# A change to a kernel

A Trainium2 kernel in raw Bass. Each change is traced through the code before it is run; then its result is given, and at the end why.

## The inputs

From the reference program:

~~~python
kernel_name = 'mk_macaron_d1_jaxref_r8_f661d2'
_drawn_inputs = setup_inputs
def setup_inputs(seed: int=0):
    np.random.seed(seed)
    _w = jnp.asarray
    def _L0_attn_setup():
        import jax, jax.numpy as jnp
        import numpy as np
        W_SEG = 256
        R = 4
        H = 16
        key = jax.random.key(seed)
        k0, k1, k2 = jax.random.split(key, 3)
        B, S, Hid = (2, 1024, 128)
        X = jax.random.normal(k0, (B, S, Hid), dtype=jnp.float32)
        Wq = jax.random.normal(k1, (Hid, Hid), dtype=jnp.float32) * 0.02
        bq = jnp.zeros((Hid,), jnp.float32)
        Wkv = jax.random.normal(k2, (Hid, 2 * Hid), dtype=jnp.float32) * 0.02
        bkv = jnp.zeros((2 * Hid,), jnp.float32)
        return {'X': X, 'Wq': Wq, 'bq': bq, 'Wkv': Wkv, 'bkv': bkv}
    _L0_attn_in = _L0_attn_setup()
    def _L0_ffn_setup():
        import jax, jax.numpy as jnp
        import numpy as np
        B, S, D, H, E = (4, 256, 128, 512, 8)
        key = jax.random.key(seed)
        ks = jax.random.split(key, 8)
        s_d = 1.0 / np.sqrt(D)
        s_h = 1.0 / np.sqrt(H)
        return {'x': jax.random.normal(ks[0], (B, S, D), dtype=jnp.float32), 'gate_w': jax.random.uniform(ks[1], (E, D), jnp.float32, -s_d, s_d), 'gate_b': jax.random.uniform(ks[2], (E,), jnp.float32, -s_d, s_d), 'w1': jax.random.uniform(ks[3], (E, H, D), jnp.float32, -s_d, s_d), 'b1': jax.random.uniform(ks[4], (E, H), jnp.float32, -s_d, s_d), 'w2': jax.random.uniform(ks[5], (E, D, H), jnp.float32, -s_h, s_h), 'b2': jax.random.uniform(ks[6], (E, D), jnp.float32, -s_h, s_h)}
    _L0_ffn_in = _L0_ffn_setup()
    _d = {'L0_attn_X': _L0_attn_in['X'], 'L0_attn_Wq': _L0_attn_in['Wq'], 'L0_attn_bq': _L0_attn_in['bq'], 'L0_attn_Wkv': _L0_attn_in['Wkv'], 'L0_attn_bkv': _L0_attn_in['bkv'], 'L0_ffn_gate_w': _L0_ffn_in['gate_w'], 'L0_ffn_gate_b': _L0_ffn_in['gate_b'], 'L0_ffn_w1': _L0_ffn_in['w1'], 'L0_ffn_b1': _L0_ffn_in['b1'], 'L0_ffn_w2': _L0_ffn_in['w2'], 'L0_ffn_b2': _L0_ffn_in['b2']}
    _x0 = _d['L0_attn_X']
    _d['L0_attn_X'] = jax.random.normal(jax.random.fold_in(jax.random.key(seed), 1), (32, 256, 128), dtype=_x0.dtype)
    del _x0
    return _d
def setup_inputs(seed=0):
    import zlib
    import numpy as np
    out = dict(_drawn_inputs(seed))
    spreads = {'L0_attn_bq': (0.0, 0.8), 'L0_attn_bkv': (0.0, 0.1)}
    factors = {'L0_attn_Wq': 8.0, 'L0_attn_Wkv': 2.919}
    for name, (base, spread) in spreads.items():
        noise = np.random.default_rng([zlib.crc32(name.encode()), seed]).standard_normal(out[name].shape)
        drawn = base * np.exp(spread * noise) if base else spread * noise
        out[name] = jnp.asarray(drawn.astype(out[name].dtype))
    for name, factor in factors.items():
        out[name] = (out[name] * factor).astype(out[name].dtype)
    return out
~~~

## The kernel

This version passes the check below. Parts that the changes do not touch are left out, as marked.

~~~python
from contextlib import ExitStack
import numpy as np
import concourse.bass as bass
from concourse import mybir
ALU = mybir.AluOpType
ACT = mybir.ActivationFunctionType
AX = mybir.AxisListType
ENGINE = mybir.EngineType
F32 = mybir.dt.float32
BF16 = mybir.dt.bfloat16
I32 = mybir.dt.int32
U32 = mybir.dt.uint32
P = 128
HEADS, HEAD_DIM, R = 16, 8, 4
CLASS_HEADS = HEADS // R
CLASS_CH = CLASS_HEADS * HEAD_DIM
ROWS = CLASS_HEADS // 2
PAIR = 2 * (HEAD_DIM + 1)
TOKENS_MAX = 8192
REGION = TOKENS_MAX // P + 1
SLOTS_MAX = 40
C_IDENT, C_TRI, C_IOTA, C_LOWER, C_HEAD, C_SLOT, C_REGION, C_EXPERT, C_END = (
# ... lines 23 to 36 left out
def macaron_kernel(nc, x, w_qkv, b_qkv, gate_w, gate_b, w1, b1, w2, b2, consts, out):
    TOKENS, D = x.shape
    E = gate_w.shape[1]
    HID = w1.shape[2]
    HC = HID // P
    CHUNKS = TOKENS // (P * R)
    TILES = TOKENS // P
    groups = {(0, 0): (0, 2), (0, 1): (2, 3), (0, 2): (5, 3), (0, 3): (8, 4), (0, 4): (12, 4),
              (1, 0): (0, 4), (1, 1): (4, 4), (1, 2): (8, 4), (1, 3): (12, 4)}
    phases = list(groups)
    phase_no = {k: i for i, k in enumerate(phases)}
    LAST = {0: 4, 1: 3}
# ... lines 49 to 53 left out
    for f in range(2):
        at = 0
        for g in range(1, LAST[f] + 1):
# ... lines 57 to 59 left out
            at = end
# ... lines 61 to 64 left out
    C_MEAN, C_RSTD, C_TOKEN = D, D + 1, D + 7
    STATS = 6
# ... lines 67 to 70 left out
    WEIGHT_SLOTS = 6
# ... lines 72 to 74 left out
    HIDDEN = 3
    SEQ = P // 2
    EPS = 1e-5
    SCALE = float(1.0 / np.sqrt(HEAD_DIM))
    QKV = 3 * CLASS_CH
    QKVG = QKV + E
    TG_MAX = max(chunks for _, chunks in groups.values()) * R
    sorted_rows = nc.dram_tensor("sorted_rows", ((1 + E * REGION) * P, W), F32, kind="Internal").ap()
    sorted_tiles = sorted_rows.rearrange("(n p) w -> n p w", p=P)
# ... lines 84 to 97 stand in the diff
    stream_no = {step: n for n, step in enumerate(stream)}
    def stream_bank(n):
        return n % 2 if stream[n][0] == "ffn0" else 0
    UNDER_WAY = 3
    pool_order = []
    for f in range(2):
        early = [("rows", (f, g), t) for g in range(LAST[f]) for t in range(groups[f, g][1] * R)]
        final = [("rows", (f, LAST[f]), t) for t in range(groups[f, LAST[f]][1] * R)]
        outs = [("out", f, i) for i in range(WORK)]
        ahead = (0, 14)[f]
        pool_order += early + outs[:ahead] + final + outs[ahead:]
    pool_no = {item: q for q, item in enumerate(pool_order)}
    def tiles_ahead_of(q):
# ... lines 111 to 120 stand in the diff
    DEVIATIONS_TILE = 68
    def number(f, i):
        return f * WORK + i
# ... lines 124 to 135 left out
    with ExitStack() as ctx:
        def sb(name, shape, dt=F32):
            return ctx.enter_context(nc.sbuf_tensor(name, shape, dt))
        def sem(name):
            return ctx.enter_context(nc.semaphore(name))
        bank = [ctx.enter_context(nc.psum_tensor(f"bank{i}", [P, 512], F32)) for i in range(2)]
        classes = ctx.enter_context(nc.psum_tensor("classes", [P, R, 512], F32))
        bank += [classes[:, r, :] for r in range(R)]
        bank += [ctx.enter_context(nc.psum_tensor(f"bank{i}", [P, 512], F32)) for i in range(6, 8)]
        cst = sb("cst", [P, C_END])
        ident = cst[:, C_IDENT:C_IDENT + P]
        expert_iota = cst[:, C_IOTA:C_IOTA + E]
        lower = cst[:, C_LOWER:C_LOWER + (E + 1) * E].rearrange("p (i e) -> p i e", e=E)
        head_mask = cst[:, C_HEAD:C_HEAD + CLASS_HEADS]
        slot_iota = cst[:, C_SLOT:C_SLOT + SLOTS_MAX]
        region_row = cst[:, C_REGION:C_REGION + E]
        expert_no = cst[:, C_EXPERT:C_EXPERT + 2 * E]
        tri = sb("tri", [P, P], BF16)
# ... lines 154 to 160 stand in the diff
        gate_b_sb = sb("gate_b_sb", [P, E])
        wqkv_sb = sb("wqkv_sb", [P, R, QKV])
        bqkv_sb = sb("bqkv_sb", [P, R, QKV])
# ... lines 164 to 174 left out
        stats_sb = sb("stats_sb", [P, CHUNKS * R, STATS])
        stats = {"ffn0": stats_sb[:], "attn": x_sb[:, :, D:D + STATS], "ffn1": stats_sb[:]}
        rstd_a = sb("rstd_a", [P, CHUNKS * R])
        mean = x_sb[:, :, C_MEAN]
        rstd = {"attn": rstd_a[:], "ffn0": x_sb[:, :, C_RSTD], "ffn1": x_sb[:, :, C_RSTD]}
        diff = sb("diff", [P, TN_MAX])
# ... lines 181 to 190 stand in the diff
        att_T = sb("att_T", [P, P])
        logits = sb("logits", [P, TG_MAX, E])
        top = sb("top", [P, TG_MAX])
# ... lines 194 to 204 left out
        before = sb("before", [P, 2 * E + 1])
# ... lines 206 to 232 left out
        inv_sum = sb("inv_sum", [P, R * CLASS_HEADS])
        attended = sb("attended", [P, 2, R * CLASS_HEADS, HEAD_DIM])
        consts_loaded, weights_loaded = sem("consts_loaded"), sem("weights_loaded")
# ... lines 236 to 242 stand in the diff
        qk_bias_loaded, k_bias_ready = sem("qk_bias_loaded"), sem("k_bias_ready")
        att_T_done, att_T_copied = sem("att_T_done"), sem("att_T_copied")
        numbered = sem("numbered")
# ... lines 246 to 254 stand in the diff
        routed, tabled = sem("routed"), sem("tabled")
        landed = [sem(f"landed{s}") for s in range(UNDER_WAY)]
        pads_stored = sem("pads_stored")
        rows_loaded = [sem(f"rows_loaded{q}") for q in range(QUADS)]
        w_staged = sem("w_staged")
        x_staged, xT_done, xT_copied = sem("x_staged"), sem("xT_done"), sem("xT_copied")
        h_done, relu_done = sem("h_done"), sem("relu_done")
        y_done, residual_ready, y_ready = sem("y_done"), sem("residual_ready"), sem("y_ready")
        y_summed = sem("y_summed")
        qkv_done, qkv_scaled, v_ready = sem("qkv_done"), sem("qkv_scaled"), sem("v_ready")
        qkT_done, q_ready, k_ready = sem("qkT_done"), sem("q_ready"), sem("k_ready")
        scores_done, shifted, exp_done = sem("scores_done"), sem("shifted"), sem("exp_done")
        probsT_done, probsT_copied = sem("probsT_done"), sem("probsT_copied")
        ctx_done, ctx_used, x2_ready = sem("ctx_done"), sem("ctx_used"), sem("x2_ready")
        block = ctx.enter_context(nc.Block())
        qkT = bank[2][:, 256:256 + 2 * P]
        def logits_bank(k):
            if k[0] == 0:
                return (bank[2], bank[3], bank[2], bank[4][:, 256:512], bank[3])[k[1]]
            return bank[3][:, 256:512]
        def ranks_of(k):
            n = (groups[k][1] * R + 1) * E
            if k[0] == 0:
                return (bank[6], bank[7], bank[6], bank[7][:, 256:512], bank[3][:, 256:512])[k[1]][:, 0:n]
            if k[1] == LAST[1]:
                return bank[3][:, 0:n]
            return bank[4][:, 256:256 + n]
        def wait_landed(eng, q):
            for m in range(max(q - UNDER_WAY + 1, 0), q + 1):
                eng.wait_ge(landed[m % UNDER_WAY], 16 * (m // UNDER_WAY + 1))
        def load4(eng, which, table, i, top):
            _, values = nc.values_load_multi_w_load_instructions(
                table[0:1, i:i + QUAD], engines=(which,), min_val=0, max_val=top,
                skip_runtime_bounds_check_because="list_tiles makes them, within the tables for any routing")
            return values
        @block.sync
        def _(sp):
            def load_chunk(c):
                sp.dma_start(x_sb[:, c * R:(c + 1) * R, 0:D], x_chunks[:, c]).then_inc(x_loaded[c], 16)
# ... lines 294 to 315 left out
            def load_rows(f, i, n):
# ... lines 317 to 319 left out
                at = load4(sp, ENGINE.SP, tile_of[f], i, E * REGION)
# ... lines 321 to 325 left out
            def store_pads(f):
                sp.wait_ge(tabled, list_no[f, LAST[f]] + 1)
                for i in range(0, E, QUAD):
                    at = load4(sp, ENGINE.SP, pad_row[f], i, (1 + (E - 1) * REGION) * P + TOKENS)
                    for j in range(QUAD):
                        sp.dma_start(sorted_rows[bass.ds(at[j], P), :], filler[:]).then_inc(pads_stored, 16)
            for f in range(2):
                for g in range(1, LAST[f] + 1):
# ... lines 334 to 336 left out
                    wait_landed(sp, pool_no["rows", (f, g), groups[f, g][1] * R - 1])
# ... lines 338 to 345 left out
                if f == 0:
                    for lo, hi, tiles in ((0, WHOLE, SETTLED), (WHOLE, CHUNKS, WORK)):
                        wait_landed(sp, pool_no["out", 0, tiles - 1])
                        for c in range(lo, hi):
                            sp.dma_start(x_sb[:, c * R:(c + 1) * R, 0:OUT_W],
                                         x1_chunks[:, c]).then_inc(x_loaded[c], 16)
            wait_landed(sp, pool_no["out", 1, WORK - 1])
        @block.gpsimd
# ... lines 354 to 360 stand in the diff
            nc.gpsimd.memset(filler[:, 0:C_TOKEN], 0.0).then_inc(fillers_made, 1)
            nc.gpsimd.iota(filler_no, [[0, 1]], base=NOBODY, channel_multiplier=0).then_inc(fillers_made, 1)
            nc.gpsimd.memset(gate_by_class[:], 0.0).then_inc(blocks_cleared, 1)
            nc.gpsimd.memset(v_pairs[:], 0.0).then_inc(blocks_cleared, 1)
            pool.wait_ge(blocks_cleared, 2)
            for h in range(2):
                s = slice(h * SEQ, (h + 1) * SEQ)
                at = h * (HEAD_DIM + 1) + HEAD_DIM
# ... lines 369 to 373 left out
            def add_attended(c):
                pool.wait_ge(ctx_used, c + 1)
                chunk = x_sb[:, c * R:(c + 1) * R, :]
                theirs = bass.AP(chunk.tensor, chunk.offset,
# ... lines 378 to 436 stand in the diff
                if item[0] == "rows":
                    _, k, t = item
                    if t == 0:
                        pool.wait_ge(routed, phase_no[k] + 1)
                    if q >= UNDER_WAY:
                        pool.wait_ge(landed[q % UNDER_WAY], 16 * (q // UNDER_WAY))
                    pool.indirect_dma_start(
                        out=sorted_rows, out_offset=bass.IndirectOffsetOnAxis(ap=rows[k][:, t:t + 1], axis=0),
                        in_=x_sb[:, groups[k][0] * R + t, :], in_offset=None).then_inc(landed[q % UNDER_WAY], 16)
                else:
                    _, f, i = item
# ... lines 448 to 450 left out
                    pool.indirect_dma_start(
                        out=(x1, out)[f], out_offset=bass.IndirectOffsetOnAxis(ap=tile_no[:, s, :], axis=0),
                        in_=y_rows[:, s, 0:(OUT_W, D)[f]], in_offset=None, bounds_check=TOKENS - 1,
                        oob_is_err=False).then_inc(landed[q % UNDER_WAY], 16)
        @block.scalar
        def _(act):
# ... lines 457 to 470 stand in the diff
                nc.scalar.activation(xc_T[:, n % 2, :, :], bank[stream_bank(n)][:, :], ACT.Copy).then_inc(xc_copied, 1)
            def experts(f):
                def relu(i):
                    n = number(f, i)
                    act.wait_ge(h_done, n + 1)
                    for c in range(HC):
                        last = nc.scalar.activation(hT[:, n % HIDDEN, c, :], bank[n % HIDDEN][:, c * P:(c + 1) * P],
                                                    ACT.Relu,
                                                    bias=stage_w[:, n % WEIGHT_SLOTS, HID + c:HID + c + 1])
                    last.then_inc(relu_done, 1)
# ... lines 481 to 495 left out
                for i in range(WORK):
# ... lines 497 to 499 left out
                    if (f, i) == (0, DEVIATIONS_TILE + 1):
                        deviation(("attn", 0))
            def attention_step(j):
                if 0 <= j + 2 < CHUNKS:
                    n = j + 2
# ... lines 505 to 514 stand in the diff
                                             .rearrange("p (s n) -> p s n", s=3), ACT.Copy,
                                             scale=rstd_a[:, i:i + 1])
                    nc.scalar.activation(raw_x1[:, n * R:(n + 1) * R, :],
                                         bank[1][:, 0:R * QKVG].rearrange("p (r n) -> p r n", r=R)[:, :, QKV:QKVG],
                                         ACT.Copy).then_inc(qkv_scaled, 1)
                if j + 3 < CHUNKS:
                    copy_chunk("attn", j + 3)
# ... lines 522 to 526 left out
                if 0 <= j + 2 < CHUNKS:
# ... lines 528 to 530 left out
                    nc.scalar.activation(q_T[:], qkT[:, 0:P], ACT.Identity, bias=qk_bias[:, 0:1]).then_inc(q_ready, 1)
                    for h in range(CLASS_HEADS):
# ... lines 533 to 545 stand in the diff
                    if c == min(at + chunks - (at == 0), CHUNKS - 1):
                        deviation(("ffn0", at))
# ... lines 548 to 550 left out
            copy_chunk("attn", 0)
# ... lines 552 to 556 left out
        def _(dve):
            count = [0]
            def done(ins):
                count[0] += 1
                return ins.then_inc(v_done, 1)
            def own():
                dve.wait_ge(v_done, count[0])
# ... lines 564 to 566 left out
            def centre_gate():
                dve.wait_ge(gate_mean_done, 1)
                nc.vector.tensor_tensor(gate_c[:], gate_sb[:], bank[4][:, 0:E], ALU.subtract).then_inc(gate_centred, 1)
                done(nc.vector.tensor_copy(gate_mean[:], bank[4][:, 0:E]))
            def centre_qkv():
                dve.wait_ge(qkv_means_done, 1)
                dve.wait_ge(gate_centred, 1)
                nc.vector.tensor_tensor(wqkv_c[:, :, 0:QKV], wqkv_sb[:],
                                        bank[5][:, 0:R * QKV].rearrange("p (r n) -> p r n", r=R),
                                        ALU.subtract).then_inc(centred, 1)
                nc.vector.tensor_copy(wqkv_c[:, :, QKV:QKVG],
                                      gate_c[:].unsqueeze(1).to_broadcast([P, R, E])).then_inc(centred, 1)
            def gate_for_attention():
# ... lines 580 to 582 left out
                for r in range(R):
                    s = slice(r * CLASS_CH, (r + 1) * CLASS_CH)
                    nc.vector.tensor_tensor(gate_by_class[s, r, :], gate_rows[s, :], gate_mean[s, :],
                                            ALU.subtract).then_inc(gate_ready, 1)
            def bias_by_head():
                dve.wait_ge(qk_bias_loaded, 16 * R * 2)
                nc.vector.tensor_scalar(k_bias[:], head_mask, qk_bias[:, 1:2], None, ALU.mult).then_inc(k_bias_ready, 1)
# ... lines 590 to 592 left out
            def variance(step):
                use, at = step
                n = norms[step] * R
                t = slice(at * R, at * R + n)
                own()
                some = stats[use][:, t]
                me, mo = some[:, :, 1], some[:, :, 4]
                done(nc.vector.tensor_tensor(diff[:, 0:n], me, mo, ALU.subtract))
                done(nc.vector.tensor_tensor(m2[:, 0:n], some[:, :, 2], some[:, :, 5], ALU.add))
                own()
                done(nc.vector.scalar_tensor_tensor(out=square[:, 0:n], in0=diff[:, 0:n], scalar=0.25,
                                                    in1=diff[:, 0:n], op0=ALU.mult, op1=ALU.mult))
                if use != "attn":
                    done(nc.vector.scalar_tensor_tensor(out=mean[:, t], in0=diff[:, 0:n], scalar=0.5, in1=mo,
# ... lines 607 to 621 stand in the diff
                return ap.unsqueeze(2).to_broadcast([P, ap.shape[1], w])
            def logits_of(k):
                n = groups[k][1] * R
                return logits_bank(k)[:, 0:n * E].rearrange("p (t e) -> p t e", e=E)
# ... lines 626 to 633 stand in the diff
                dve.sem_inc(logits_taken, 1)
            def pick(k):
                at, chunks = groups[k]
# ... lines 637 to 656 stand in the diff
                done(nc.vector.tensor_tensor(hit[:, some], logits[:, some], per_token(top[:, some]), ALU.is_ge))
                yield
                own()
                done(nc.vector.tensor_tensor(hit[:, some], hit[:, some], per_expert(expert_iota, n), ALU.mult))
                yield
                own()
                done(nc.vector.tensor_reduce(first[:, some], hit[:, some], AX.X, ALU.min))
                yield
                own()
                if phase_no[k]:
                    dve.wait_ge(ranks_done, phase_no[k])
                nc.vector.tensor_tensor(onehot[:, some], per_expert(expert_iota, n), per_token(first[:, some]),
                                        ALU.is_equal).then_inc(onehot_ready, 1)
                yield
            def place_rows(k):
# ... lines 672 to 674 left out
                dve.wait_ge(ranks_done, phase_no[k] + 1)
# ... lines 676 to 687 left out
                nc.vector.tensor_copy(rows[k][:], rows_f[:, t]).then_inc(routed, 1)
                yield
            def list_tiles(k):
# ... lines 691 to 763 left out
            def some(steps, n):
# ... lines 765 to 769 left out
            def experts(f, chores):
# ... lines 771 to 803 left out
                def take_moments(i):
                    n, s = number(f, i), ring(f, i)
                    dve.wait_ge(y_summed, n + 1)
                    nc.vector.bn_stats(y_rows[:, s, D:OUT_W], y_rows[:, s, 0:D]).then_inc(y_ready, 1)
# ... lines 808 to 828 left out
            def attention_step(j):
                if 0 <= j - 1 < CHUNKS:
# ... lines 831 to 836 left out
                    got = bank[6][:, 0:R * ROWS * PAIR].rearrange("p (w d) -> p w d", d=HEAD_DIM + 1)
                    done(nc.vector.reciprocal(inv_sum[:], got[:, :, HEAD_DIM]))
                    own()
                    nc.vector.tensor_tensor(mine, got[:, :, 0:HEAD_DIM],
                                            inv_sum[:].unsqueeze(2).to_broadcast([P, R * CLASS_HEADS, HEAD_DIM]),
                                            ALU.mult).then_inc(ctx_used, 1)
# ... lines 843 to 848 stand in the diff
                for g in range(LAST[1]):
# ... lines 850 to 858 stand in the diff
                    m = row_max[:, 8 * s:8 * s + 8].rearrange("p (r h) -> p r h", r=2)
                    done(nc.vector.tensor_reduce(m, sc, AX.X, ALU.max))
                    own()
                    nc.vector.tensor_tensor(
                        probs[:, n % 2, 2 * s:2 * s + 2, :].rearrange("p r (h q) -> p r h q", q=SEQ), sc,
                        m.unsqueeze(3).to_broadcast([P, 2, CLASS_HEADS, SEQ]), ALU.subtract).then_inc(shifted, 1)
# ... lines 865 to 868 left out
                if 0 <= j + 2 < CHUNKS:
                    n = j + 2
                    dve.wait_ge(qkv_scaled, n + 1)
                    for b in range(2):
                        s = slice(b * SEQ, (b + 1) * SEQ)
                        for h in range(2):
# ... lines 875 to 877 left out
                            last = nc.vector.tensor_tensor(
                                v_pairs[h * SEQ:(h + 1) * SEQ, n % V_SLOTS, :, :, b, col:col + HEAD_DIM],
                                pair(qkv[:, 2, :, :]), pair(bqkv_sb[:, :, 2 * CLASS_CH:]), ALU.add)
                    last.then_inc(v_ready, 1)
                if 0 <= j - 1 < CHUNKS:
                    dve.wait_ge(att_T_done, j)
                    nc.vector.tensor_copy(att_T[:], bank[0][:, 0:P]).then_inc(att_T_copied, 1)
                if placing:
                    whole(placing)
            def first_moments(lo, hi):
                for c in range(lo, hi):
                    dve.wait_ge(x_loaded[c], 16)
                    moments("ffn0", c)
            dve.wait_ge(numbered, 2)
            first_moments(0, 1)
            centre_gate()
# ... lines 894 to 945 stand in the diff
            bias_by_head()
            dve.wait_ge(blocks_cleared, 2 + 2 * V_SLOTS)
            for j in STEPS:
# ... lines 949 to 965 stand in the diff
        def _(pe):
            def transpose_chunk(use, c):
                n = stream_no[use, c]
                pe.wait_ge(x_loaded[c], 16 if use == "ffn0" else 32)
                depth = 2 if use == "ffn0" else 1
# ... lines 971 to 974 left out
                for r in range(R):
                    last = nc.tensor.transpose(bank[stream_bank(n)][:, r * P:(r + 1) * P], x_sb[:, c * R + r, 0:D],
                                               ident)
                last.then_inc(xc_done, 1)
            def gate(c):
# ... lines 980 to 982 left out
                for r in range(R):
                    t = (c - groups[k][0]) * R + r
                    last = nc.tensor.matmul(logits_bank(k)[:, t * E:(t + 1) * E], xc_T[:, n % 2, r, :], gate_c[:],
                                            start=True, stop=True)
                last.then_inc(logits_done, 1)
            def gate_attended(c):
                k = next(k for k in phases if k[0] == 1 and groups[k][0] <= c < sum(groups[k]))
                at = (c - groups[k][0]) * R * E
# ... lines 991 to 996 left out
            def rank(k):
                n = groups[k][1] * R
                at = ranks_of(k)
                pe.wait_ge(onehot_ready, phase_no[k] + 1)
                for t in range(n):
                    later = at[:, (t + 1) * E:(n + 1) * E].rearrange("p (t e) -> p t e", e=E)
                    last = nc.tensor.matmul(later, ones[:], onehot[:, t:t + 1, :].to_broadcast([P, n - t, E]),
                                            start=(t == 0), stop=(t == n - 1), skip_group_check=True)
                    if t == 0:
                        nc.tensor.matmul(at[:, 0:n * E], tri[:], onehot[:, 0:n].rearrange("p t e -> p (t e)"),
                                         start=False, stop=False, skip_group_check=True)
                last.then_inc(ranks_done, 1)
            def experts(f, chores):
# ... lines 1010 to 1015 left out
                def hidden(i):
# ... lines 1017 to 1022 left out
                    for c in range(HC):
                        last = nc.tensor.matmul(bank[n % HIDDEN][:, c * P:(c + 1) * P],
# ... lines 1025 to 1027 left out
                def output(i):
# ... lines 1029 to 1032 left out
                    for c in range(HC):
                        last = nc.tensor.matmul(bank[4 + n % 2][:, 0:D], hT[:, n % HIDDEN, c, :],
                                                w2_sb[:, bass.ds(expert[i], 1), c, :], start=(c == 0), stop=(c == HC - 1))
                    last.then_inc(y_done, 1)
# ... lines 1037 to 1057 left out
            def attention_step(j):
                if 0 <= j + 2 < CHUNKS:
# ... lines 1060 to 1064 left out
                    for r in range(R):
                        last = nc.tensor.matmul(bank[1][:, r * QKVG:(r + 1) * QKVG], xc_T[:, m % 2, r, :],
                                                wqkv_c[:, r, :], start=True, stop=True)
                    last.then_inc(qkv_done, 1)
                if j + 3 < CHUNKS:
                    transpose_chunk("attn", j + 3)
# ... lines 1071 to 1079 stand in the diff
                    pe.wait_ge(k_ready, n + 1)
                    if n >= 1:
                        pe.wait_ge(shifted, 2 * n)
                    else:
                        pe.wait_ge(y_summed, WORK)
                    for r in range(R):
                        rows_r = slice(r * CLASS_CH, (r + 1) * CLASS_CH)
                        for b in range(2):
                            s = slice(b * SEQ, (b + 1) * SEQ)
# ... lines 1089 to 1094 stand in the diff
                    for s in range(2):
                        pe.wait_ge(exp_done, 2 * j + s + 1)
                        for u in range(4):
                            r, w = 2 * s + u // 2, u % 2
                            last = nc.tensor.transpose(bank[6 + s][:, u * P:(u + 1) * P],
                                                       probs[:, j % 2, r, w * P:(w + 1) * P], ident)
                        last.then_inc(probsT_done, 1)
                if 0 <= j - 1 < CHUNKS:
                    c = j - 1
                    pe.wait_ge(ctx_used, c + 1)
                    pe.wait_ge(xc_copied, CHUNKS + min(CHUNKS, j + 4))
# ... lines 1106 to 1109 left out
                if 0 <= j + 2 < CHUNKS:
                    pe.wait_ge(qkv_scaled, j + 3)
                    if j + 1 >= 0:
                        pe.wait_ge(shifted, 2 * (j + 1) + 1)
                        pe.wait_ge(q_ready, j + 2)
                        pe.wait_ge(k_ready, j + 2)
                    for s in range(2):
                        last = nc.tensor.transpose(qkT[:, s * P:(s + 1) * P],
                                                   qkv[:, s, :, :].rearrange("p r n -> p (r n)"), ident)
                    last.then_inc(qkT_done, 1)
                if 0 <= j < CHUNKS:
                    pe.wait_ge(v_ready, j + 1)
                    for s in range(2):
                        pe.wait_ge(probsT_copied, 2 * j + s + 1)
                        for u in range(4 * s, 4 * s + 4):
                            for b in range(2):
                                q = slice(b * SEQ, (b + 1) * SEQ)
                                last = nc.tensor.matmul(bank[6][q, u * PAIR:(u + 1) * PAIR], probsT[:, u, q],
                                                        v_pairs[:, j % V_SLOTS, u // ROWS, u % ROWS, b, :],
                                                        start=True, stop=True)
                    last.then_inc(ctx_done, 1)
# ... lines 1131 to 1133 left out
            pe.wait_ge(average_made, 1)
            nc.tensor.matmul(bank[4][:, 0:E], average[:], gate_sb[:], start=True, stop=True).then_inc(gate_mean_done, 1)
# ... lines 1136 to 1154 left out
            pe.wait_ge(routed, phase_no[0, LAST[0] - 1] + 1)
# ... lines 1156 to 1164 left out
def kernel(L0_attn_X, L0_attn_Wq, L0_attn_bq, L0_attn_Wkv, L0_attn_bkv, L0_ffn_gate_w, L0_ffn_gate_b,
# ... lines 1166 to 1170 left out
    e, hid, _ = np.shape(L0_ffn_w1)
# ... lines 1172 to 1188 left out
    for name, a in arrays.items():
        a = np.ascontiguousarray(a)
        maps[f"in_{name}"] = a
        args.append(nc.dram_tensor(f"in_{name}", a.shape, mybir.dt.from_np(a.dtype), kind="ExternalInput").ap())
    args.append(nc.dram_tensor("out_x", arrays["x"].shape, F32, kind="ExternalOutput").ap())
    macaron_kernel(nc, *args)
    got = run_bass_kernel_spmd(nc, [maps], core_ids=[0])
    return got.results[0]["out_x"].reshape(shape)
~~~

## The check

Each version is built for the chip and then run in the instruction-level simulator with its race detector on. The run must end, and the outputs must be finite and agree with the reference within bounds. A version can fail by a data race, a semaphore race, a deadlock, NaN or inf, wrong values, a read of memory that it has not written, or a refusal by the build. The simulator fills memory that was never written with NaN and refuses most reads of bytes that still belong to an earlier tile.

## Change 1, to the kernel above

~~~diff
--- before.py
+++ after.py
@@ -84,14 +84,20 @@
     x1 = nc.dram_tensor("x1", (TOKENS, OUT_W), F32, kind="Internal").ap()
     x_chunks = x.rearrange("(c p r) d -> p c r d", p=P, r=R)
     x1_chunks = x1.rearrange("(c p r) d -> p c r d", p=P, r=R)
+    WHOLE = groups[0, LAST[0]][0]
+    SETTLED = WHOLE * R + E - 1
+    FIRST = 4
     norms = {**{("ffn0", at): chunks for (f, _), (at, chunks) in groups.items() if f == 0},
-             ("attn", 0): 4, ("attn", 4): groups[0, LAST[0]][0] - 4, ("attn", groups[0, LAST[0]][0]): groups[0, LAST[0]][1],
-             **{("ffn1", at): chunks for (f, _), (at, chunks) in groups.items() if f == 1}}
+             ("attn", 0): FIRST, ("attn", FIRST): WHOLE - FIRST, ("ffn1", 0): groups[1, 0][1],
+             ("attn", WHOLE): CHUNKS - WHOLE,
+             **{("ffn1", groups[1, g][0]): groups[1, g][1] for g in range(1, LAST[1] + 1)}}
     norm_no = {step: i for i, step in enumerate(norms)}
     TN_MAX = max(norms.values()) * R
-    WHOLE = groups[0, LAST[0]][0]
-    SETTLED = WHOLE * R + E - 1
     STEPS = range(-3, CHUNKS + 2)
+    NORM_TURN = {0: [("attn", FIRST)], WHOLE - 4: [("attn", WHOLE)]}
+    for (f, _), (at, chunks) in groups.items():
+        if f == 1:
+            NORM_TURN.setdefault(at + chunks + 1, []).append(("ffn1", at))
     stream = [("ffn0", c) for c in range(CHUNKS)]
     for j in STEPS:
         stream += [("attn", j + 3)] * (j + 3 < CHUNKS)
@@ -111,10 +117,9 @@
         f = int(q >= len(pool_order) // 2)
         k = q - pool_no["rows", (f, 2), 0]
         return f, max(2 * k // 3 - (7, 4)[f], 0)
-    beside_rows = {0: [("deviations", 4), ("deviations", WHOLE)] + [("add", c) for c in range(5)] + [("scale", (1, 0)), ("add", 5), ("add", 6)],
-                   2: [("add", 7)], 6: [("add", 8)], 7: [("scale", (1, 1))], 9: [("add", 9)], 12: [("add", 10)],
-                   16: [("add", 11)], 20: [("add", 12)], 21: [("scale", (1, 2))], 22: [("add", 13)],
-                   26: [("add", 14)], 30: [("add", 15)], 34: [("scale", (1, LAST[1]))]}
+    beside_rows = {0: [("add", c) for c in range(6)], 3: [("add", 6)], 7: [("add", 7)], 11: [("add", 8)],
+                   15: [("add", 9)], 17: [("add", 10)], 21: [("add", 11)], 25: [("add", 12)], 29: [("add", 13)],
+                   33: [("add", 14)], 37: [("add", 15)]}
     row = pool_no["rows", (1, 0), 0]
     beside = {row + at: todo for at, todo in beside_rows.items()}
     RANK_TILE = (1, 12)
@@ -154,7 +159,6 @@
         ones = sb("ones", [P, P], BF16)
         average = sb("average", [P, P])
         eps = sb("eps", [P, 1])
-        power = sb("power", [P, 1])
         w_pack = sb("w_pack", [P, E, PACK])
         w2_sb = sb("w2_sb", [P, E, HC, D])
         gate_sb = sb("gate_sb", [P, E])
@@ -181,10 +185,7 @@
         square = sb("square", [P, TN_MAX])
         m2 = sb("m2", [P, TN_MAX])
         var = sb("var", [P, TN_MAX])
-        std = sb("std", [P, TN_MAX])
-        pool_diff, pool_square = sb("pool_diff", [P, TN_MAX]), sb("pool_square", [P, TN_MAX])
-        pool_m2, pool_var = sb("pool_m2", [P, TN_MAX]), sb("pool_var", [P, TN_MAX])
-        exp_first = sb("exp_first", [P, 1])
+        log_var = sb("log_var", [P, TN_MAX])
         xc_T = sb("xc_T", [P, 2, R, P])
         raw = sb("raw", [P, TG_MAX, E])
         raw_x1 = sb("raw_x1", [P, CHUNKS * R, E])
@@ -236,7 +237,7 @@
         gate_loaded, gate_b_loaded = sem("gate_loaded"), sem("gate_b_loaded")
         x_loaded = [sem(f"x_loaded{c}") for c in range(CHUNKS)]
         pack_loaded, w2_loaded = sem("pack_loaded"), sem("w2_loaded")
-        average_made, eps_made, power_made = sem("average_made"), sem("eps_made"), sem("power_made")
+        average_made, eps_made = sem("average_made"), sem("eps_made")
         gate_mean_done, qkv_means_done = sem("gate_mean_done"), sem("qkv_means_done")
         gate_centred, centred = sem("gate_centred"), sem("centred")
         gate_rows_loaded, gate_ready = sem("gate_rows_loaded"), sem("gate_ready")
@@ -246,9 +247,7 @@
         fillers_made, fillers_stored = sem("fillers_made"), sem("fillers_stored")
         blocks_cleared = sem("blocks_cleared")
         v_done = sem("v_done")
-        var_ready, std_ready, rstd_ready = sem("var_ready"), sem("std_ready"), sem("rstd_ready")
-        rest_ready, logits_ready = sem("rest_ready"), sem("logits_ready")
-        g_done = sem("g_done")
+        var_ready, log_ready, rstd_ready = sem("var_ready"), sem("log_ready"), sem("rstd_ready")
         xc_done, xc_copied = sem("xc_done"), sem("xc_copied")
         logits_done, logits_taken = sem("logits_done"), sem("logits_taken")
         onehot_ready, ranks_done = sem("onehot_ready"), sem("ranks_done")
@@ -354,7 +353,6 @@
         def _(pool):
             nc.gpsimd.memset(average[:], 1.0 / P).then_inc(average_made, 1)
             nc.gpsimd.memset(eps[:], EPS).then_inc(eps_made, 1)
-            nc.gpsimd.memset(power[:], -0.5).then_inc(power_made, 1)
             nc.gpsimd.iota(token_no.rearrange("p (c r) -> p c r", r=R), [[P * R, CHUNKS], [1, R]], base=0,
                            channel_multiplier=R).then_inc(numbered, 1)
             nc.gpsimd.memset(x_sb[:, :, D:C_TOKEN], 0.0).then_inc(numbered, 1)
@@ -378,59 +376,9 @@
                                  [chunk.ap[0], [W + HEAD_DIM, R], [R * HEAD_DIM, CLASS_HEADS], [1, HEAD_DIM]])
                 nc.gpsimd.tensor_tensor(theirs, theirs, attended[:, c % 2].rearrange("p (r h) d -> p r h d", r=R),
                                         ALU.add).then_inc(x2_ready, 1)
-            count = [0]
-            def done(ins):
-                count[0] += 1
-                return ins.then_inc(g_done, 1)
-            def own():
-                pool.wait_ge(g_done, count[0])
-            def variance(step):
-                use, at = step
-                n = norms[step] * R
-                t = slice(at * R, at * R + n)
-                some = stats[use][:, t]
-                me, mo = some[:, :, 1], some[:, :, 4]
-                done(nc.gpsimd.tensor_tensor(pool_diff[:, 0:n], me, mo, ALU.subtract))
-                done(nc.gpsimd.tensor_tensor(pool_m2[:, 0:n], some[:, :, 2], some[:, :, 5], ALU.add))
-                own()
-                done(nc.gpsimd.tensor_scalar(pool_diff[:, 0:n], pool_diff[:, 0:n], 0.5, None, ALU.mult))
-                done(nc.gpsimd.tensor_scalar(pool_m2[:, 0:n], pool_m2[:, 0:n], 1.0 / D, EPS, ALU.mult, ALU.add))
-                own()
-                done(nc.gpsimd.tensor_tensor(pool_square[:, 0:n], pool_diff[:, 0:n], pool_diff[:, 0:n], ALU.mult))
-                if use != "attn":
-                    done(nc.gpsimd.tensor_tensor(mean[:, t], pool_diff[:, 0:n], mo, ALU.add))
-                own()
-                done(nc.gpsimd.tensor_tensor(pool_var[:, 0:n], pool_m2[:, 0:n], pool_square[:, 0:n], ALU.add))
-                own()
-                return nc.gpsimd.tensor_tensor(rstd[use][:, t], pool_var[:, 0:n], power[:].to_broadcast([P, n]),
-                                               ALU.pow)
-            def deviations(at):
-                pool.wait_ge(power_made, 1)
-                for c in range(at, at + norms["attn", at]):
-                    pool.wait_ge(x_loaded[c], 32)
-                variance(("attn", at)).then_inc(rest_ready, 1)
-                pool.wait_ge(rest_ready, norm_no["attn", at] - norm_no["attn", 0])
-            def scale_logits(k):
-                at, n = groups[k][0] * R, groups[k][1] * R
-                pool.wait_ge(gate_b_loaded, 16)
-                pool.wait_ge(logits_taken, phase_no[k] + 1)
-                done(variance(("ffn1", groups[k][0])))
-                own()
-                pool.wait_ge(onehot_ready, phase_no[k])
-                done(nc.gpsimd.tensor_tensor(logits[:, 0:n], raw[:, 0:n],
-                                             rstd["ffn1"][:, at:at + n].unsqueeze(2).to_broadcast([P, n, E]), ALU.mult))
-                own()
-                nc.gpsimd.tensor_tensor(logits[:, 0:n], logits[:, 0:n],
-                                        gate_b_sb[:].unsqueeze(1).to_broadcast([P, n, E]),
-                                        ALU.add).then_inc(logits_ready, 1)
             for q, item in enumerate(pool_order):
-                for what, *which in beside.get(q, ()):
-                    if what == "add":
-                        add_attended(*which)
-                    elif what == "scale":
-                        scale_logits(*which)
-                    else:
-                        deviations(*which)
+                for _, c in beside.get(q, ()):
+                    add_attended(c)
                 f, tiles = tiles_ahead_of(q)
                 if tiles:
                     pool.wait_ge(relu_done, f * WORK + tiles)
@@ -457,14 +405,19 @@
             act.dma_start(cst[:], consts).then_inc(consts_loaded, 16)
             act.dma_start(gate_sb[:], gate_w).then_inc(gate_loaded, 16)
             act.dma_start(gate_b_sb[:], gate_b.partition_broadcast(P)).then_inc(gate_b_loaded, 16)
-            act.wait_ge(eps_made, 1)
-            nc.scalar.activation(exp_first[:], eps[:], ACT.Sqrt)
+            act.preload_act_table_set("natural_log_exp_and_others")
             act.dma_start(wqkv_sb[:], w_qkv).then_inc(weights_loaded, 16)
             act.dma_start(bqkv_sb[:], b_qkv.partition_broadcast(P)).then_inc(weights_loaded, 16)
             def deviation(step):
+                use, at = step
                 act.wait_ge(var_ready, norm_no[step] + 1)
                 n = norms[step] * R
-                nc.scalar.activation(std[:, 0:n], var[:, 0:n], ACT.Sqrt, bias=eps[:]).then_inc(std_ready, 1)
+                if norm_no[step]:
+                    act.wait_ge(rstd_ready, norm_no[step])
+                nc.scalar.activation(log_var[:, 0:n], var[:, 0:n], ACT.Ln, bias=eps[:]).then_inc(log_ready, 1)
+                act.wait_ge(log_ready, norm_no[step] + 1)
+                nc.scalar.activation(rstd[use][:, at * R:at * R + n], log_var[:, 0:n], ACT.Exp,
+                                     scale=-0.5).then_inc(rstd_ready, 1)
             def copy_chunk(use, c):
                 n = stream_no[use, c]
                 act.wait_ge(xc_done, n + 1)
@@ -505,10 +458,8 @@
                     act.wait_ge(qkv_done, n + 1)
                     if n >= 1:
                         act.wait_ge(v_ready, n)
-                    if n == 0:
-                        act.wait_ge(rstd_ready, norm_no["attn", 0] + 1)
-                    elif ("attn", n) in norms:
-                        act.wait_ge(rest_ready, norm_no["attn", n] - norm_no["attn", 0])
+                    if ("attn", n) in norms:
+                        act.wait_ge(rstd_ready, norm_no["attn", n] + 1)
                     for r in range(R):
                         i = n * R + r
                         nc.scalar.activation(qkv[:, :, r, :], bank[1][:, r * QKVG:r * QKVG + QKV]
@@ -533,13 +484,14 @@
                         last = nc.scalar.activation(k_by_head[:, h, :], qkT[:, P:2 * P], ACT.Identity,
                                                     bias=k_bias[:, h:h + 1], scale=head_mask[:, h:h + 1])
                     last.then_inc(k_ready, 1)
-                    if j + 2 == 0:
-                        nc.scalar.activation(exp_first[:], cst[:, C_IDENT:C_IDENT + 1], ACT.Exp)
+                for step in NORM_TURN.get(j, ()):
+                    deviation(step)
                 if 0 <= j + 1 < CHUNKS:
                     for s in range(2):
                         act.wait_ge(shifted, 2 * (j + 1) + s + 1)
                         part = probs[:, (j + 1) % 2, 2 * s:2 * s + 2, :]
                         nc.scalar.activation(part, part, ACT.Exp, scale=SCALE).then_inc(exp_done, 1)
+            act.wait_ge(eps_made, 1)
             for c in range(CHUNKS):
                 copy_chunk("ffn0", c)
                 for at, chunks in (groups[0, g] for g in range(LAST[0] + 1)):
@@ -607,15 +559,9 @@
                                                         op0=ALU.mult, op1=ALU.add))
                 own()
                 if norm_no[step]:
-                    dve.wait_ge(std_ready, norm_no[step])
+                    dve.wait_ge(rstd_ready, norm_no[step])
                 nc.vector.scalar_tensor_tensor(out=var[:, 0:n], in0=m2[:, 0:n], scalar=1.0 / D, in1=square[:, 0:n],
                                                op0=ALU.mult, op1=ALU.add).then_inc(var_ready, 1)
-            def invert(step):
-                use, at = step
-                n = norms[step] * R
-                dve.wait_ge(std_ready, norm_no[step] + 1)
-                nc.vector.reciprocal(rstd[use][:, at * R:at * R + n], std[:, 0:n]).then_inc(rstd_ready, 1)
-                dve.wait_ge(rstd_ready, norm_no[step] + 1)
             def per_expert(ap, w):
                 return ap.unsqueeze(1).to_broadcast([P, w, ap.shape[1]])
             def per_token(ap, w=E):
@@ -626,8 +572,6 @@
             def take_logits(k):
                 at, n = groups[k][0] * R, groups[k][1] * R
                 dve.wait_ge(logits_done, sum(groups[k]) + k[0] * CHUNKS)
-                if k[1]:
-                    dve.wait_ge(logits_ready, k[1])
                 own()
                 done(nc.vector.tensor_tensor(raw[:, 0:n], logits_of(k), raw_x1[:, at:at + n, :], ALU.add))
                 own()
@@ -637,20 +581,22 @@
                 n = chunks * R
                 some = slice(0, n)
                 if k[0] == 0:
-                    scale = rstd["ffn0"][:, at * R:at * R + n]
                     dve.wait_ge(logits_done, sum(groups[k]))
-                    own()
-                    done(nc.vector.tensor_tensor(logits[:, some], logits_of(k), per_token(scale), ALU.mult))
-                    own()
+                    got = logits_of(k)
+                else:
+                    got = raw[:, some]
+                use = f"ffn{k[0]}"
+                dve.wait_ge(rstd_ready, norm_no[use, at] + 1)
+                own()
+                done(nc.vector.tensor_tensor(logits[:, some], got, per_token(rstd[use][:, at * R:at * R + n]), ALU.mult))
+                yield
+                own()
+                if k[0] == 0:
                     dve.sem_inc(logits_taken, 1)
-                    yield
-                    own()
                     dve.wait_ge(gate_b_loaded, 16)
-                    done(nc.vector.tensor_tensor(logits[:, some], logits[:, some], per_expert(gate_b_sb[:], n), ALU.add))
-                    yield
-                    own()
-                else:
-                    dve.wait_ge(logits_ready, k[1] + 1)
+                done(nc.vector.tensor_tensor(logits[:, some], logits[:, some], per_expert(gate_b_sb[:], n), ALU.add))
+                yield
+                own()
                 done(nc.vector.tensor_reduce(top[:, some], logits[:, some], AX.X, ALU.max))
                 yield
                 own()
@@ -843,6 +789,11 @@
                 if 0 <= j - 2 < CHUNKS:
                     dve.wait_ge(x2_ready, j - 1)
                     moments("ffn1", j - 2)
+                for step in NORM_TURN.get(j, ()):
+                    if step[0] == "attn":
+                        for c in range(step[1], step[1] + norms[step]):
+                            dve.wait_ge(x_loaded[c], 32)
+                    variance(step)
                 if 0 <= j + 1 < CHUNKS:
                     dve.wait_ge(scores_done, j + 2)
                 placing = None
@@ -850,9 +801,8 @@
                     seen = sum(groups[1, g])
                     if j == seen + 1:
                         take_logits((1, g))
-                    if j == seen + 3:
+                    if j == seen + 2:
                         placing = place_rows((1, g))
-                        next(placing)
                 def shift(s):
                     n = j + 1
                     sc = classes[:, 2 * s:2 * s + 2, 0:CLASS_HEADS * SEQ].rearrange("p r (h q) -> p r h q", q=SEQ)
@@ -894,52 +844,42 @@
             first_moments(1, 2)
             variance(("ffn0", 0))
             first_moments(2, 3)
-            invert(("ffn0", 0))
             whole(pick((0, 0)))
             first_moments(3, 4)
             whole(place_rows((0, 0)))
             first_moments(4, 5)
             variance(("ffn0", 2))
             first_moments(5, 6)
-            invert(("ffn0", 2))
             whole(pick((0, 1)))
             first_moments(6, 8)
             whole(place_rows((0, 1)))
             variance(("ffn0", 5))
             first_moments(8, 9)
-            invert(("ffn0", 5))
             whole(pick((0, 2)))
             whole(list_tiles((0, 1)))
             whole(place_rows((0, 2)))
             first_moments(9, 12)
             variance(("ffn0", 8))
             first_moments(12, 14)
-            invert(("ffn0", 8))
             whole(pick((0, 3)))
             first_moments(14, 16)
             variance(("ffn0", 12))
             whole(place_rows((0, 3)))
             centre_qkv()
-            def inverted(step):
-                invert(step)
-                yield
             def attended_deviations():
-                for c in range(norms["attn", 0]):
+                for c in range(FIRST):
                     dve.wait_ge(x_loaded[c], 32)
-                yield
                 variance(("attn", 0))
                 yield
             def by_tile(steps, at, chores):
                 for n, step in enumerate(steps):
                     chores.setdefault(at + n // 2, []).append(step)
             last = (0, LAST[0])
-            invert(("ffn0", groups[last][0]))
             whole(pick(last))
             chores = {}
             by_tile([list_tiles((0, 2))] * 11, 0, chores)
             by_tile([place_rows(last)] * 4 + [list_tiles((0, 3))] * 11 + [list_tiles(last)] * 11, 6, chores)
-            by_tile([attended_deviations()] * 2, DEVIATIONS_TILE, chores)
-            by_tile([inverted(("attn", 0))], DEVIATIONS_TILE + 2, chores)
+            by_tile([attended_deviations()], DEVIATIONS_TILE, chores)
             dve.wait_ge(pack_loaded, 16 * (E + 2))
             experts(0, chores)
             gate_for_attention()
@@ -949,17 +889,17 @@
                 attention_step(j)
                 for g in range(LAST[1]):
                     seen = sum(groups[1, g])
-                    if j == seen + 2:
+                    if j == seen + 1:
                         whole(pick((1, g)))
                     if (1, g) in spans and g < LAST[1] - 1:
-                        if j == seen + 4:
+                        if j == seen + 3:
                             listing = list_tiles((1, g))
-                        if seen + 4 <= j < seen + 7:
+                        if seen + 3 <= j < seen + 6:
                             some(listing, 4)
             last = (1, LAST[1])
             take_logits(last)
             chores = {}
-            by_tile([list_tiles((1, LAST[1] - 1))] * 11 + [pick(last)] * 5, 1, chores)
+            by_tile([list_tiles((1, LAST[1] - 1))] * 11 + [pick(last)] * 7, 1, chores)
             by_tile([place_rows(last)] * 4 + [list_tiles(last)] * 11, RANK_TILE[1] + 2, chores)
             experts(1, chores)
         @block.tensor
@@ -1071,9 +1011,6 @@
                 if 0 <= j - 2:
                     pe.wait_ge(shifted, 2 * min(j + 1, CHUNKS))
                     gate_attended(j - 2)
-                for g in range(LAST[1]):
-                    if j == sum(groups[1, g]) + 3:
-                        rank((1, g))
                 if 0 <= j + 1 < CHUNKS:
                     n = j + 1
                     pe.wait_ge(q_ready, n + 1)
@@ -1089,6 +1026,9 @@
                             last = nc.tensor.matmul(classes[s, r, 0:CLASS_HEADS * SEQ], q_T[rows_r, s],
                                                     k_by_head[rows_r, :, s], start=True, stop=True)
                     last.then_inc(scores_done, 1)
+                for g in range(LAST[1]):
+                    if j == sum(groups[1, g]) + 2:
+                        rank((1, g))
                 if 0 <= j < CHUNKS:
                     if j >= 1:
                         pe.wait_ge(ctx_used, j)
~~~

### Trace

1. The diff, in order.
   - `norms` is reordered, `FIRST = 4` and `NORM_TURN` are added, and `beside_rows` keeps adds only.
   - `power`, `std`, the `pool_*` tiles and `exp_first` go. `log_var` comes.
   - Semaphores `power_made`, `std_ready`, `rest_ready`, `logits_ready` and `g_done` go. `log_ready` comes.
   - Pool loses `variance`, `deviations` and `scale_logits`.
   - ACT preloads a table set. `deviation` becomes Ln then Exp, run in attention steps at `NORM_TURN`.
   - DVE loses `invert`, `pick` scales both layers, `variance` runs at `NORM_TURN`, and the pick and place steps move one earlier. `next(placing)` goes.
   - PE moves `rank((1, g))` from before the scores at sum+3 to after them at sum+2.

2. Norm numbers. The ffn0 steps are 0 to 4. Then come attn 0 = 5, attn 4 = 6, ffn1 0 = 7, attn 12 = 8, and ffn1 4, 8, 12 = 9, 10, 11. `NORM_TURN` gives j=0: 6, j=5: 7, j=8: 8, j=9: 9, j=13: 10, j=17: 11. `STEPS` ends at 17, so each is run and in rising order on both engines. The largest norm is 8 chunks, 32 columns, which is `TN_MAX`.

3. Can `var` or `log_var` be overwritten early? DVE has `dve.wait_ge(rstd_ready, norm_no[step])`, and the previous Exp is complete only after its Ln. ACT waits on the same value before the next Ln and on `log_ready` before Exp. Increments of `rstd_ready` come from ACT alone. The first trip has no wait because nothing precedes it. These orders hold.

4. Are attention scales ready? At n=0 ACT waits for 6, supplied at expert tile 69. At n=4 (j=2) it waits for 7, supplied at j=0. At n=12 (j=10) it waits for 9, supplied at j=8. The DVE variances first wait `x_loaded[c]` for 32.

5. Do mean and rstd destroy statistics? Attention stats start at column D and ffn1 rstd is D+1. Chunks 0 to 3 are overwritten at j=5 after norm 5 read them; 4 to 7 at j=9 after the read at j=0; 12 to 15 at j=17 after the read at j=8. DVE's `own()` and `var_ready` put each earlier read in front. At j=5 `moments("ffn1", 3)` also precedes the variance. No overlap remains.

6. Pool order. DVE step j needs the add of j-2. Adds 0 to 5 stand before any ffn1 row. Row 0 waits for `routed` from j=6, and add 6 is needed only at j=8. Row 16 waits for j=10, with adds through 9 before it; row 32 waits for j=14, with adds through 13. The last add is at row 37, where k=5 and 2*5//3-4 is negative, so the printed return line asks for no expert tile. No cycle shows.

7. The pick pieces. Yields follow the scale, bias, max, compare, multiply, min and one-hot: seven, as `[pick(last)] * 7` expects. With 11 list steps the 18 end at tile 1+17//2 = 9, before `RANK_TILE` 12. The release of ffn0 logits still follows `own()`. The wait for `gate_b_loaded` on DVE before its add keeps that input guarded.

8. Operands of the new ACT work: Ln has `bias=eps[:]`, `eps_made` is waited on before the loop, and Exp uses an immediate scale. The Trainium skill's "ScalarE: Activation LUTs" says one set holds both exp and ln. Variance is not negative and EPS is added, so Ln is finite. The Trainium skill does not describe the preload call; its name matches the set.

9. `rank` at j=6, k=(1,0). `ranks_of` gives `bank[4][:, 256:256 + n]` with n = 17*8 = 136. `bank[4]` is `classes[:, 2, :]`. PE now issues the scores of n=7, `last.then_inc(scores_done, 1)` brings the count to 8, and then `rank` writes bank 4, columns 256 to 391, on all partitions.

10. What does DVE do then? It has `dve.wait_ge(scores_done, j + 2)`, which is 8, and may run `shift`. For s=1, `sc = classes[:, 2 * s:2 * s + 2, 0:CLASS_HEADS * SEQ]` reads banks 4 and 5, columns 0 to 255. Does a wait keep `rank` off bank 4? Its printed wait is `onehot_ready`, raised by DVE at the end of step 5, before these reads. The increment on the scores is before the rank matmuls, so it does not cover them either.

11. Before the change the order was different: the gate's `pe.wait_ge(shifted, 2 * min(j + 1, CHUNKS))` had closed the prior reads, `rank` ran, and the scores followed. `scores_done` then covered the rank writes because PE matmuls complete in order. The move drops that cover. The Trainium skill's "PSUM — Partial Sum Buffer" says a TensorE write and a VectorE read in one bank and quadrant collide even at disjoint columns.

12. Could `ranks_done` order it? DVE waits for it inside `place_rows`. The removed `next(placing)` stood before the shifts. The printed call is now `whole(placing)` at the end of the step, after both shifts. Lines 865 to 868, where the shifts are called, are left out and could advance `placing` between them; the printed lines show no such wait.

13. A second exposure has the same cause. If ranks are read in `whole(placing)`, PE's scores at j=7 wait for `shifted` 16, raised by the shifts of step 6, and write bank 4 while DVE may still read columns 256 onward. The former `next(placing)` stood before those shifts. The exact reading lines are left out. The pattern repeats at j=10 and j=14.

14. Weighing: the norm chain, Pool order and Ln/Exp data close. The printed lines leave bank 4 shared by PE's `rank` and DVE's `shift(1)` with no order between them, first at j=6. The forecast is a PSUM bank race, less sure because the calls of `shift` are unprinted.

Verdict before the run: it fails with a data race (chance of passing: 45 in 100).

### Result

The version failed with a data race.

~~~text
PsumBankConflict: PSUM bank conflict (core 0): DVE READ(classes) and the earlier PE WRITE(classes) both use PSUM bank 4, partitions 0-31, and nothing orders them: the earlier instruction is PE instruction #1165 and engine DVE is only synchronized with PE instructions through #1148.
Prior Instruction I-13390 :  PE Matmult out=[dt.float32@classes_set+1408:[[2048, 128], [1, 8]]] in=[dt.bfloat16@onehot_set+120:[[128, 128], [1, 8]], dt.bfloat16@ones_set:[[128, 128], [1, 128]]] start_tensor_calc=False stop_tensor_calc=True tile_size=(128, 128) tile_position=(0, 0)  update:S[ranks_done]++1
Current Instruction I-7736 : DVE TensorReduce out=[dt.float32@row_max_set+8:[[16, 128], [1, 8]]] in=[dt.float32@classes_set+1024:[[2048, 128], [512, 2], [64, 4], [1, 64]]] op=AluOpType.max axis=AxisListType.X  update:S[v_done]++1
~~~

## Trying a fix

Steps 9 to 12 found this. PE #1165 is the closing `rank` matmul with `ranks_done`, in bank 4; the DVE TensorReduce is `shift`, synchronized only through #1148. A repair must put `rank` under `scores_done`; step 13's later rank reads also need `next(placing)` before the shifts.

~~~diff
--- before.py
+++ after.py
@@ -804,4 +804,5 @@
                     if j == seen + 2:
                         placing = place_rows((1, g))
+                        next(placing)
                 def shift(s):
                     n = j + 1
@@ -1012,4 +1013,7 @@
                     pe.wait_ge(shifted, 2 * min(j + 1, CHUNKS))
                     gate_attended(j - 2)
+                for g in range(LAST[1]):
+                    if j == sum(groups[1, g]) + 2:
+                        rank((1, g))
                 if 0 <= j + 1 < CHUNKS:
                     n = j + 1
@@ -1027,7 +1031,4 @@
                                                     k_by_head[rows_r, :, s], start=True, stop=True)
                     last.then_inc(scores_done, 1)
-                for g in range(LAST[1]):
-                    if j == sum(groups[1, g]) + 2:
-                        rank((1, g))
                 if 0 <= j < CHUNKS:
                     if j >= 1:
~~~

At step 6 PE waits for `shifted` 14, ranks, then scores; `scores_done` 8 covers both writes before DVE reads. `next(placing)` likely reads the ranks before `shifted` permits the next scores. One-hots come from step 5, so PE's earlier wait closes no visible cycle. The one-step advance stays. The main risk is a fault in the new norm schedule that this race hid. Chance of passing: 84 in 100.

The patched version passed the check.

The pass agrees with the cause: `rank` now precedes `scores_done`, one step earlier than before the change. The patch is a cure, though it was not run on a chip. It gives up `rank` after the scores and the late first piece of `place_rows`. The hunk `next(placing)` was not tested alone; that "later rank reads also need" it is only likely, since the reading lines are left out. The "must" of the try is too strict: `place_rows` holds `dve.wait_ge(ranks_done, phase_no[k] + 1)`, so `next(placing)` before the shifts would likely order the reported pair without moving `rank`. The two hunks were run together, so the pass does not tell which of them is needed.

## Why change 1 failed

The deciding rule is the one that step 11 names: two engines must not access one bank and quadrant at once, even at disjoint columns. Before the change `rank` stood ahead of the scores, so `scores_done` covered its writes. The `next(placing)` ahead of the shifts likely covered them too, by the wait for `ranks_done`; the change took away both. A chip raises `PSUM_COLLISION` and colliding reads mostly return wrong data, so timing overlap would harm it.

The trace in hindsight. The forecast of the trace was right, and steps 9 to 11 decided it. The result settles the doubt in step 12: nothing in the left-out lines orders that `shift` read after `rank`.

The second exposure, in step 13, was not reported by the run. It is likely real in the failing version; the patched version puts `next(placing)` back before the shifts, which likely closes it. The last sentence of step 13 holds for the pair of `rank` and `shift`, but not for this second exposure at j=14: at j=15 `j + 1` equals `CHUNKS`, so no scores follow. The table preload that step 8 accepted by its name is likely sound, since it also stands in the patched version, which passed.

To carry over. When PE work that writes a shared PSUM bank is moved past the matmul whose semaphore readers wait on, list every other engine's access to that bank in the same quadrants, at any columns, and find the wait that now covers the moved writes and the later reads of their result.
